# A change to a kernel

A Trainium2 kernel in raw Bass. Each change is traced through the code before it is run; then its result is given, and at the end why.

## The inputs

From the reference program:

~~~python
kernel_name = 'mk_seq_preln_d2_jaxref_r8_d0d6a0'
~~~

The reference program's inputs, by name, type and shape:

~~~text
L0_attn_x: float32 [2, 1024, 128]
L0_attn_w_qkv: float32 [128, 384]
L0_attn_w_proj: float32 [128, 128]
L0_attn_b_proj: float32 [128]
L0_ffn_w_gate: float32 [352, 128]
L0_ffn_w_up: float32 [352, 128]
L0_ffn_w_down: float32 [128, 352]
L1_attn_Wq: float32 [6, 128, 128]
L1_attn_bq: float32 [6, 128]
L1_attn_Wk: float32 [6, 128, 128]
L1_attn_bk: float32 [6, 128]
L1_attn_Wv: float32 [6, 128, 128]
L1_attn_bv: float32 [6, 128]
L1_attn_Wo: float32 [6, 128, 128]
L1_attn_bo: float32 [6, 128]
L1_attn_W1: float32 [6, 128, 512]
L1_attn_b1: float32 [6, 512]
L1_attn_W2: float32 [6, 512, 128]
L1_attn_b2: float32 [6, 128]
L1_attn_ln1_g: float32 [6, 128]
L1_attn_ln1_b: float32 [6, 128]
L1_attn_ln2_g: float32 [6, 128]
L1_attn_ln2_b: float32 [6, 128]
L1_attn_lnf_g: float32 [128]
L1_attn_lnf_b: float32 [128]
L1_ffn_W1: float32 [128, 512]
L1_ffn_b1: float32 [512]
L1_ffn_W2: float32 [512, 128]
L1_ffn_b2: float32 [128]
~~~

## The kernel

This version passes the check below. Parts that the changes do not touch are left out, as marked.

~~~python
from contextlib import ExitStack
import concourse.bass as bass
from concourse import mybir
F32 = mybir.dt.float32
BF16 = mybir.dt.bfloat16
I32 = mybir.dt.int32
ACT = mybir.ActivationFunctionType
ALU = mybir.AluOpType
AX = mybir.AxisListType
P = 128
D = 128
B, S = 2, 1024
H, HD = 16, 8
NB = S // P
NT = B * NB
CH = 512
TC = CH // P
NC = NT // TC
CB = NC // B
HG = 4
NG = H // HG
VW = HD + 1
VT = H * VW
NP = 3
R_PAIR = NP * NP * HD
NBIT = 10
R_A = R_PAIR + NBIT
R_B = R_A + NP
PBUF = 3
PIECE = 256
LAG = 2
LAYERS = 6
HID = 512
NHID = HID // P
FF0 = 352
QB = 16
EPS = 1e-5
SCALE = float(HD) ** -0.5
GRID_UP = (5.0, 3.5, 2.5)
GRID_LOW = (0.25, 0.75, 1.25, 1.75)
def groups_of(sparse):
    groups, bundles = [], []
    for r in range(NB):
        halves = [0, 1] if (r == 0 or not sparse) else [None]
        for half in halves:
            width = CH if half is not None else P * (1 << (3 - bin(r).count("1")))
            per = CH // width
            first = len(groups)
            for h in range(0, HG, per):
                groups.append((r, half, list(range(h, h + per)), width))
            bundles.append((r, half, width, first, len(groups) - first))
    return groups, bundles
def blocks(ap, r, half):
    if half is not None:
        return ap[:, half * CH:(half + 1) * CH]
    v = ap.rearrange("p (a b c t) -> p a b c t", a=2, b=2, c=2)
    return {1: lambda: v[:, :, :, 0, :], 2: lambda: v[:, :, 0, :, :], 4: lambda: v[:, 0, :, :, :],
            3: lambda: v[:, :, 0, 0, :], 5: lambda: v[:, 0, :, 0, :], 6: lambda: v[:, 0, 0, :, :],
            7: lambda: v[:, 0, 0, 0, :]}[r]()
def out_parts(r, half, width):
    if half is not None:
        return [(half, 0, width)]
    if r & 4:
        return [(0, 0, width)]
    return [(0, 0, width // 2), (1, width // 2, width // 2)]
def bank_cols(ap, r, half):
    if half is not None:
        return ap
    v = ap.rearrange("p (b c t) -> p b c t", b=2, c=2)
    return {0: lambda: v, 1: lambda: v[:, :, 0, :], 2: lambda: v[:, 0, :, :],
            3: lambda: v[:, 0, 0, :]}[r & 3]()
def products_of(bundles, groups_n):
# ... lines 73 to 85 left out
    return at
def piece_cols(ap, r, half, piece):
    if piece is None:
        return bank_cols(ap, r, half)
    x, w = piece
    if half is not None:
        return ap[:, x:x + w]
    v = bank_cols(ap, r, half)
    if r & 3 == 0:
        return ap[:, x:x + w]
    if w == 2 * P:
        return v
    return v[:, x // P:x // P + 1, :]
class Half:
    def __init__(self, off, reg=None):
        self.off, self.reg, self.b = off, reg, off % B
    def __add__(self, d):
        return Half(self.off + d, self.reg)
    def wait(self, eng, s, n, per):
        n += self.off * per
        if self.reg is None:
            if n > 0:
                eng.wait_ge(s, n)
        else:
            assert n > 0, (s, n)
            eng.wait_ge(s, self.reg * (B * per) + n)
class Attn:
    def __init__(self, sem, tag, sparse, halves):
        self.sparse, self.halves = sparse, halves
        self.groups, self.bundles = groups_of(sparse)
        self.n = len(self.groups)
        self.nb = len(self.bundles)
        self.steps = NG * self.n
        self.products = products_of(self.bundles, self.n)
        self.lead = self.n + (7 if sparse else 10)
        self.post = self.lead + LAG + 4
        self.drain = self.post + JOBS_END
        self.bundle_of = {}
        for k, (_, _, _, first, cnt) in enumerate(self.bundles):
            for g in range(first, first + cnt):
                self.bundle_of[g] = (k, g - first)
        def s(name):
            return sem(f"{tag}_{name}")
        self.ht_filled, self.ht_ready = s("ht_filled"), s("ht_ready")
        self.qk_filled, self.qk_evac = s("qk_filled"), s("qk_evac")
        self.qk_res, self.qk_mid, self.qk_split = s("qk_res"), s("qk_mid"), s("qk_split")
        self.q_written, self.k_written = s("q_written"), s("k_written")
        self.stack = [s(f"stack{i}") for i in range(NG)]
        self.v_filled, self.v_evac = s("v_filled"), s("v_evac")
        self.a_scored, self.a_reduced = s("a_scored"), s("a_reduced")
        self.mx = s("mx")
        self.mt_filled, self.mt_evac = s("mt_filled"), s("mt_evac")
        self.m_written, self.m_loaded = s("m_written"), s("m_loaded")
        self.b_scored, self.b_exped = s("b_scored"), s("b_exped")
        self.av_done = s("av_done")
        self.o_evac = s("o_evac")
        self.ot_filled, self.ot_read = s("ot_filled"), s("ot_read")
        self.rec, self.at_ready = s("rec"), s("at_ready")
        self.aht_filled, self.aht_ready = s("aht_filled"), s("aht_ready")
        self.wo_filled, self.res = s("wo_filled"), s("res")
        self.hb_step = s("hb_step")
        if not sparse:
            return
        self.bqs = s("bqs")
        self.em_ready = s("em_ready")
        self.u_step = s("u_step")
        self.vm_filled, self.vm_scaled, self.vm_added = s("vm_filled"), s("vm_scaled"), s("vm_added")
    def alive(self, half):
        return half.reg is not None or 0 <= half.off < self.halves
    def at(self, half, u, lag):
        x = u - lag
        if x < 0:
            half, x = half + -1, x + self.steps
        return (half, *divmod(x, self.n)) if self.alive(half) and 0 <= x < self.steps else (None, 0, -1)
    def unit_end(self, half, u, lag):
        half, g, n = self.at(half, u, lag + 1)
        return (half, g) if half is not None and n == self.n - 1 else (None, 0)
JOBS = {
# ... lines 164 to 167 left out
JOBS_END = 27
MXN = 6
def build(nc, io):
    ctx = ExitStack()
    with ctx:
        def sb(name, shape, dt=F32):
            return ctx.enter_context(nc.sbuf_tensor(name, shape, dt))
        def sem(name):
            return ctx.enter_context(nc.semaphore(name))
        X = sb("X", [P, NT, D])
        N = sb("N", [P, NT, D])
        HB = sb("HB", [P, NT, D])
        HT = sb("HT", [P, NT * P])
        QS = sb("QS", [P, NG, HG, S], BF16)
        KS = sb("KS", [P, NG, HG, S], BF16)
        V = sb("V", [P, NT * VT + 32])
        VU = sb("VU", [P, B, NB, VT])
        PB = sb("PB", [P, PBUF, HG * CH])
        OT = sb("OT", [P, S])
        ON = sb("ON", [P, NT, H, VW])
        PQ = sb("PQ", [P, NP, S], BF16)
        PK = sb("PK", [P, NP, S], BF16)
# ... lines 190 to 192 left out
        negm = sb("negm", [P, P])
        floors = sb("floors", [P, 2, NB])
        pos = HT[:, NB * D:2 * NB * D].rearrange("p (t d) -> p t d", d=D)
        wE = sb("wE", [P, 3, D])
        cE = sb("cE", [P, 4])
        rE = sb("rE", [P, 4, D])
        wL = sb("wL", [P, D + 2 * HID])
        cL = sb("cL", [P, 2 + NHID])
        rL = sb("rL", [P, 3, D])
        bqs = sb("bqs", [P, 1])
        mx = sb("mx", [P, 2, HG, NB])
        mxb = sb("mxb", [P, 2, HG, NB])
        mres = sb("mres", [P, HG, NB])
        mp = sb("mp", [P, NP, HG, NB], BF16)
        mt = sb("mt", [NP * HG * NB, P], BF16)
        emx = sb("emx", [P, 2, HG, NB])
        em = sb("em", [P, B, NG, HG, NB])
        rec = sb("rec", [P, NT, H])
        bst = sb("bst", [P, 2, TC, 6])
        mv = sb("mv", [P, NT, 2])
        vareps = sb("vareps", [P, NT])
        rstd = sb("rstd", [P, NT])
        mhalf = sb("mhalf", [P, NT])
        rider = sb("rider", [P, 2 * NC])
        vmt = sb("vmt", [P, 3 * VT])
        x32 = sb("x32", [P, 2, CH])
        FF = sb("FF", [P, CB, NHID, CH])
        def psum(name):
            return ctx.enter_context(nc.psum_tensor(name, [P, 2, CH], F32))
        pA, pB, pO, pG = psum("pA"), psum("pB"), psum("pO"), psum("pG")
        scq = nc.dram_tensor("scq", (B, NP, NP, P, S), BF16, kind="Internal").ap()
        sck = nc.dram_tensor("sck", (B, NP, P, S), BF16, kind="Internal").ap()
        scm = nc.dram_tensor("scm", (B, NG, NP, HG * S), BF16, kind="Internal").ap()
        A0 = Attn(sem, "a0", False, B)
        A1 = Attn(sem, "a1", True, B * LAYERS)
        x_in = sem("x_in")
        consts_in = sem("consts_in")
        made = sem("made")
        mask_in = sem("mask_in")
        wE_in, wL_in = sem("wE_in"), sem("wL_in")
        class LN:
            def __init__(self, sems, before=0):
                self.st, self.ag, self.ve, self.rs, self.ready = sems
                self.off = before * NC
        def ln_sems(tag):
            return [sem(f"{tag}_{k}") for k in ("stats", "aggr", "vareps", "rstd", "ready")]
        ln_outer = ln_sems("ln")
        lnA, lnB, lnC, lnF, lnD = (LN(ln_outer, k) for k in range(5))
        ln1, ln2 = LN(ln_sems("ln1")), LN(ln_sems("ln2"))
        def ln_wait(eng, s, ln, c, half):
            if half is None:
                eng.wait_ge(s, ln.off + c + 1)
            else:
                half.wait(eng, s, c % CB + 1, CB)
        def ln_stats(v, ln, src, c, half=None, wait_col=0):
            for i in range(TC):
                ins = v.bn_stats(bst[:, c % 2, i, :], src[:, TC * c + i, :])
            ins.then_inc(ln.st, 1)
            ln_wait(v, ln.st, ln, c, half)
            if half is not None:
                v.memset(rider[:, wait_col + c:wait_col + c + 1], 0.0)
            for i in range(TC):
                ins = v.bn_aggr(mv[:, TC * c + i, :], bst[:, c % 2, i, :])
            ins.then_inc(ln.ag, 1)
            ln_wait(v, ln.ag, ln, c, half)
            v.tensor_scalar(vareps[:, TC * c:TC * c + TC], mv[:, TC * c:TC * c + TC, 1], EPS, None,
                            ALU.add).then_inc(ln.ve, 1)
        def ln_norm(v, ln, src, dst, c, half=None, ready=None):
            ln_wait(v, ln.rs, ln, c, half)
            for i in range(TC):
                t = TC * c + i
                ins = v.tensor_scalar(dst[:, t, :], src[:, t, :], mv[:, t, 0:1], rstd[:, t:t + 1],
                                      ALU.subtract, ALU.mult)
            ins.then_inc(ln.ready if ready is None else ready, 1)
        def ln_pow(g, ln, c, half=None):
            ln_wait(g, ln.ve, ln, c, half)
            a = slice(TC * c, TC * c + TC)
            g.tensor_tensor(rstd[:, a], vareps[:, a], mhalf[:, a], ALU.pow).then_inc(ln.rs, 1)
        VM_TILES = [(0, 3), (3, 3), (6, 2)]
        VMN = len(VM_TILES)
        FN = CB * (NHID + 1)
        def transposes(pe, src, c):
            for i in range(TC):
                ins = pe.transpose(pG[:, c % 2, i * P:(i + 1) * P], src[:, TC * c + i, :], ident[:, :])
            return ins
        def pe_job(pe, a, half, name, ready, last):
            chunks = range(CB * half.b, CB * half.b + CB)
            hw = half.wait
            if name == "ht":
                hw(pe, ready, CB, CB)
                last()
                for c in chunks:
                    transposes(pe, N, c).then_inc(a.ht_filled, 1)
                return lambda: hw(pe, a.ht_ready, CB, CB)
            if name in ("qk0", "qk1"):
                j = int(name[2])
                hw(pe, a.ht_ready, CB, CB)
                last()
                for k in range(2):
                    c = chunks[j]
                    pe.matmul(pG[:, k, :], wE[:, k, :], HT[:, c * CH:(c + 1) * CH], start=True, stop=True)\
                        .then_inc(a.qk_filled, 1)
                return lambda: hw(pe, a.qk_evac, 2 * j + 2, 2 * CB)
            if name == "v":
                hw(pe, a.ht_ready, CB, CB)
                last()
                for c in chunks:
                    for i in range(TC):
                        t = TC * c + i
# ... lines 302 to 305 left out
            if name in ("vm01", "vm2"):
# ... lines 307 to 309 left out
                for z in zs:
                    i0, cnt = VM_TILES[z]
                    for k in range(cnt):
                        out = pG[:, z % 2, k * VT:(k + 1) * VT]
                        pe.matmul(out, ones[:, :], VU[:, half.b, NB - 1, :], start=True, stop=False)
                        ins = pe.matmul(out, negm[:, :], VU[:, half.b, NB - 1 - i0 - k, :], start=False, stop=True)
                    ins.then_inc(a.vm_filled, 1)
                return lambda: hw(pe, a.vm_scaled, zs[-1] + 1, VMN)
            if name == "aht":
                hw(pe, a.at_ready, CB, CB)
                last()
                for c in chunks:
                    transposes(pe, N, c).then_inc(a.aht_filled, 1)
                return lambda: hw(pe, a.aht_ready, CB, CB)
            if name in ("wo0", "wo1"):
                j = int(name[2])
                hw(pe, a.aht_ready, CB, CB)
                last()
                c = chunks[j]
                for i in range(TC):
                    t = TC * c + i
                    ins = pe.matmul(pG[:, c % 2, i * P:(i + 1) * P], HT[:, t * P:(t + 1) * P], wL[:, 0:D],
                                    start=True, stop=True)
                ins.then_inc(a.wo_filled, 1)
                return last if j == 0 else lambda: hw(pe, a.res, CB, CB)
            if name == "ft":
                hw(pe, ln1.ready, CB, CB)
                last()
                for c in chunks:
                    transposes(pe, N, c).then_inc(F1.ht_filled, 1)
                return lambda: hw(pe, F1.ht_ready, CB, CB)
# ... lines 341 to 362 left out
        def job_of(a, engine, half, u):
            j = u - a.post
            name = JOBS[engine].get(j)
            if name is None:
                return None, None
            if j >= JOBS_END:
                return (half + 1, name) if a.alive(half + 1) else (None, None)
            if not a.sparse and name[:2] not in ("ah", "wo", "di", "re"):
                return None, None
            return (half + -1, name) if a.alive(half + -1) else (None, None)
        def pe_half(pe, a, half, steps, ready, last):
            for u in range(steps):
                h, g, n = a.at(half, u, 0)
# ... lines 376 to 439 left out
        def buffer_of(a, half, g, k):
            assert half.reg is None or B * NG * a.nb % PBUF == 0
            return ((half.off * NG + g) * a.nb + k) % PBUF
        def act_job(act, a, half, name):
            chunks = range(CB * half.b, CB * half.b + CB)
            hw = half.wait
            def to_ht(filled, ready, scale, bias):
                for j, c in enumerate(chunks):
                    hw(act, filled, j + 1, CB)
                    act.activation(HT[:, c * CH:(c + 1) * CH], pG[:, c % 2, :], ACT.Identity, scale=scale, bias=bias)\
                        .then_inc(ready, 1)
            if name == "ht":
                if a.sparse:
# ... lines 453 to 517 left out
        def dve_job(v, a, half, name):
# ... lines 519 to 543 left out
            elif name in ("vm01", "vm2"):
                hw(v, a.em_ready, NG, NG)
                hw(v, a.ot_read, 2 * NG, 2 * NG)
                for z in ((0, 1) if name == "vm01" else (2,)):
# ... lines 548 to 555 left out
                    v.tensor_tensor(tmp, pG[:, z % 2, 0:cnt * VT].rearrange("p (t h w) -> p t h w", t=cnt, w=VW),
                                    scl, ALU.mult).then_inc(a.vm_scaled, 1)
                    hw(v, a.vm_scaled, z + 1, VMN)
                    v.tensor_tensor(on, on, tmp, ALU.add).then_inc(a.vm_added, 1)
            elif name == "div":
                if a.sparse:
# ... lines 562 to 572 left out
            elif name in ("res0", "res1"):
# ... lines 574 to 579 left out
                v.tensor_tensor(dst[:, ts, :], pG[:, c % 2, :].rearrange("p (t d) -> p t d", t=TC),
                                HB[:, ts, :], ALU.add).then_inc(a.res, 1)
                if a.sparse:
                    hw(v, a.res, j + 1, CB)
# ... lines 584 to 587 left out
            elif name in ("out0", "out1"):
# ... lines 589 to 593 left out
                v.tensor_tensor(N[:, ts, :], pG[:, c % 2, :].rearrange("p (t d) -> p t d", t=TC), HB[:, ts, :],
                                ALU.add).then_inc(F1.out, 1)
                hw(v, F1.out, j + 1, CB)
                ln_stats(v, ln2, N, c, half, NC)
            else:
                ln_norm(v, ln2, N, N, chunks[int(name[4])], half, ln_in)
        def dve_half(v, a, half, steps):
            for u in range(steps):
                h, g, n = a.at(half, u, 0)
                if h is not None:
                    r, cols, heads, width = a.groups[n]
                    h.wait(v, a.a_scored, u + 1, a.steps)
                    if n == 0:
                        h.wait(v, a.mx, MXN * (g - 1), MXN * NG)
                        if a.sparse:
                            h.wait(v, a.em_ready, g - 1, NG)
                    dst = (mxb if cols == 1 else mx)[:, g % 2, heads[0]:heads[-1] + 1, r]
                    v.tensor_reduce(dst, pA[:, u % 2, :].rearrange("p (h w) -> p h w", w=width), AX.X, ALU.max)\
                        .then_inc(a.a_reduced, 1)
                    if n == a.n - 1:
                        m, e = mx[:, g % 2, :, :], emx[:, g % 2, :, :]
                        def mxw(i):
                            h.wait(v, a.mx, MXN * g + i, MXN * NG)
                        h.wait(v, a.a_reduced, u + 1, a.steps)
                        if a.sparse:
                            v.tensor_tensor(m[:, :, 0], m[:, :, 0], mxb[:, g % 2, :, 0], ALU.max)\
                                .then_inc(a.mx, 1)
                        else:
                            v.tensor_tensor(m, m, mxb[:, g % 2, :, :], ALU.max).then_inc(a.mx, 1)
                        mxw(1)
                        if a.sparse:
                            v.tensor_tensor(e, m, floors[:, 1:2, :].to_broadcast([P, HG, NB]), ALU.max)
                            v.tensor_tensor(m, m, floors[:, 0:1, :].to_broadcast([P, HG, NB]), ALU.max)\
                                .then_inc(a.mx, 1)
                        else:
                            v.tensor_copy(e, m).then_inc(a.mx, 1)
                        mxw(2)
                        h.wait(v, a.mt_filled, g, NG)
                        v.tensor_scalar(mp[:, 0, :, :], m, -1.0, None, ALU.mult).then_inc(a.mx, 1)
                        mxw(3)
                        v.scalar_tensor_tensor(mres[:, :, :], m, -1.0, mp[:, 0, :, :], ALU.mult, ALU.subtract)\
                            .then_inc(a.mx, 1)
                        mxw(4)
                        v.tensor_copy(mp[:, 1, :, :], mres[:, :, :]).then_inc(a.mx, 1)
                        mxw(5)
                        v.tensor_tensor(mp[:, 2, :, :], mres[:, :, :], mp[:, 1, :, :], ALU.subtract)\
                            .then_inc(a.mx, 1)
                h, name = job_of(a, "dve", half, u)
                if h is not None:
                    dve_job(v, a, h, name)
        def pool_residual(g, half, step, ready, gam, bet, bias):
            ts = slice(half.b * NB, half.b * NB + NB)
            def rows(ap):
                return ap.unsqueeze(1).to_broadcast([P, NB, D])
            half.wait(g, ready, CB, CB)
            if half.b == 0:
                g.tensor_tensor(bet, bet, bias, ALU.add)
            g.tensor_tensor(HB[:, ts, :], N[:, ts, :], rows(gam), ALU.mult).then_inc(step, 1)
            half.wait(g, step, 1, 2)
            g.tensor_tensor(HB[:, ts, :], HB[:, ts, :], rows(bet), ALU.add).then_inc(step, 1)
        def pool_early(g, half):
            a = A1
            wait_early(g, half)
            pool_residual(g, half, a.hb_step, ln_in, rE[:, 0, :], rE[:, 1, :], rE[:, 3, :])
            half.wait(g, a.v_evac, CB, CB)
            b = half.b
            (half + -1).wait(g, a.u_step, 4, 4)
            vb = V[:, b * NB * VT:(b + 1) * NB * VT].rearrange("p (x k w) -> p x k w", k=2, w=VT)
            ub = VU[:, b, :, :]
            q = ub.rearrange("p (x k) w -> p x k w", k=2)
            g.tensor_tensor(q[:, :, 1, :], vb[:, :, 1, :], vb[:, :, 0, :], ALU.add).then_inc(a.u_step, 1)
            g.tensor_copy(q[:, :, 0, :], vb[:, :, 0, :]).then_inc(a.u_step, 1)
            for bit in (1, 2):
                half.wait(g, a.u_step, bit + 1, 4)
                q = ub.rearrange("p (x k y) w -> p x k (y w)", k=2, y=1 << bit)
                g.tensor_tensor(q[:, :, 1, :], q[:, :, 1, :], q[:, :, 0, :], ALU.add).then_inc(a.u_step, 1)
        def pool_late(g, half):
            for c in range(CB):
                ln_pow(g, ln1, CB * half.b + c, half)
            wait_late(g, half)
            pool_residual(g, half, hb2, ln1.ready, rL[:, 0, :], rL[:, 1, :], rL[:, 2, :])
            for c in range(CB):
                ln_pow(g, ln2, CB * half.b + c, half)
        def load_stack(sp, a, half, g):
            (half + -1).wait(sp, a.b_scored, (g + 1) * a.n, a.steps)
            hs = slice(HG * g, HG * (g + 1))
            q = scq[half.b].rearrange("i j (d h) t -> (i j d) h t", h=H)
            k = sck[half.b].rearrange("j (d h) t -> (j d) h t", h=H)
            sp.dma_start(QS[0:R_PAIR, g, :, :], q[:, hs, :]).then_inc(a.stack[g], 16)
            for i in range(NP):
                sp.dma_start(KS[i * NP * HD:(i + 1) * NP * HD, g, :, :], k[:, hs, :]).then_inc(a.stack[g], 16)
        def write_parts(sp, a, half):
            b = half.b
            half.wait(sp, a.qk_split, 2 * CB, 2 * CB)
            for j in range(NP):
                sp.dma_start(scq[b, :, j].rearrange("i p t -> p i t"), PQ[:, :, :]).then_inc(a.q_written, 16)
            sp.dma_start(sck[b].rearrange("j p t -> p j t"), PK[:, :, :]).then_inc(a.k_written, 16)
            half.wait(sp, a.q_written, 48, 48)
            half.wait(sp, a.k_written, 16, 16)
        def move_max(sp, a, half, g):
            scr = scm[half.b, g]
            half.wait(sp, a.mt_evac, g + 1, NG)
            sp.dma_start(scr.rearrange("a (x t) -> (a x) t", t=P), mt[:, :]).then_inc(a.m_written, 16)
            half.wait(sp, a.m_written, 16 * (g + 1), 16 * NG)
            sp.dma_start(QS[R_A:R_B, g, :, :].rearrange("p h t -> p (h t)"), scr).then_inc(a.m_loaded, 16)
        def sp_half(sp, a, half, between=None):
            cur, prev, nxt = a.alive(half), a.alive(half + -1), a.alive(half + 1)
            if prev:
                move_max(sp, a, half + -1, NG - 1)
            if cur:
                load_stack(sp, a, half, 2)
                move_max(sp, a, half, 0)
                load_stack(sp, a, half, 3)
                move_max(sp, a, half, 1)
            if between is not None:
                between()
            if cur:
                move_max(sp, a, half, 2)
            if nxt:
                write_parts(sp, a, half + 1)
                load_stack(sp, a, half + 1, 0)
                load_stack(sp, a, half + 1, 1)
        def sp_first(sp, a):
            write_parts(sp, a, Half(0))
            for g in range(2):
                load_stack(sp, a, Half(0), g)
        FFN = []
        for c in range(NC + 1):
            if c < NC:
                FFN += [("hid", c, m) for m in range(NHID)]
            if c >= 1:
                FFN.append(("out", c - 1, 0))
        class Ffn:
            def __init__(self, tag):
                self.ht_filled, self.ht_ready = sem(f"{tag}_ht_filled"), sem(f"{tag}_ht_ready")
                self.filled = sem(f"{tag}_filled")
                self.hid = sem(f"{tag}_hid")
                self.out = sem(f"{tag}_out")
        def ffn_count(upto, kind):
            return sum(1 for u in FFN[:upto] if u[0] == kind)
        def pe_ffn(pe, f, ready, off, w1, w2):
            for z, (kind, c, m) in enumerate(FFN):
                if kind == "hid" and m == 0:
                    pe.wait_ge(ready, off + c + 1)
                    if c >= 2:
                        pe.wait_ge(f.ht_ready, c - 1)
                    for i in range(TC):
                        ins = pe.transpose(pA[:, c % 2, i * P:(i + 1) * P], N[:, TC * c + i, :], ident[:, :])
                    ins.then_inc(f.ht_filled, 1)
                    pe.wait_ge(f.ht_ready, c + 1)
                if z >= 2:
                    k2 = FFN[z - 2][0]
                    pe.wait_ge(f.hid if k2 == "hid" else f.out, ffn_count(z - 1, k2))
                if kind == "hid":
                    pe.matmul(pG[:, z % 2, :], w1[:, m * P:(m + 1) * P], HT[:, c * CH:(c + 1) * CH],
                              start=True, stop=True).then_inc(f.filled, 1)
                else:
                    pe.wait_ge(f.hid, NHID * (c + 1))
                    for i in range(TC):
                        for k in range(NHID):
                            ins = pe.matmul(pG[:, z % 2, i * P:(i + 1) * P], FF[:, c % 2, k, i * P:(i + 1) * P],
                                            w2[:, k * D:(k + 1) * D], start=(k == 0), stop=(k == NHID - 1))
                    ins.then_inc(f.filled, 1)
        def act_ffn(act, f, func, b1):
            for z, (kind, c, m) in enumerate(FFN):
                if kind != "hid":
                    continue
                if m == 0:
                    act.wait_ge(f.ht_filled, c + 1)
                    act.activation(HT[:, c * CH:(c + 1) * CH], pA[:, c % 2, :], ACT.Identity).then_inc(f.ht_ready, 1)
                act.wait_ge(f.filled, z + 1)
                act.activation(FF[:, c % 2, m, :], pG[:, z % 2, :], func, bias=b1[:, m:m + 1]).then_inc(f.hid, 1)
        class Chain:
            def __init__(self, eng, s):
                self.eng, self.s, self.n = eng, s, 0
            def __call__(self, ins):
                self.n += 1
                ins.then_inc(self.s, 1)
                self.eng.wait_ge(self.s, self.n)
        def quantise(v, link, x, scr):
            t, big, sc, rs = scr
            nb = x.shape[1] // QB
            def split(ap):
                return ap.rearrange("p (b k) -> p b k", k=QB)
            def wide(s):
                return s.unsqueeze(2).to_broadcast([P, nb, QB])
            link(v.tensor_reduce(sc, split(x), AX.X, ALU.max, apply_absolute_value=True))
            link(v.tensor_scalar(sc, sc, 1.0 / 6.0, 1e-12, ALU.mult, ALU.max))
            link(v.reciprocal(rs, sc))
            link(v.tensor_scalar(rs, rs, 1.0 - 2.0 ** -22, None, ALU.mult))
            link(v.tensor_tensor(split(t), split(x), wide(rs), ALU.mult))
            link(v.tensor_scalar(big.bitcast(I32), t.bitcast(I32), 0x7f800000, None, ALU.bitwise_and))
            link(v.tensor_scalar(big, big, 1.0, 1.5 * 2.0 ** 22, ALU.max, ALU.mult))
            link(v.tensor_tensor(t, t, big, ALU.add))
            link(v.tensor_tensor(t, t, big, ALU.subtract))
            link(v.tensor_tensor(split(x), split(t), wide(sc), ALU.mult))
        Q_STEPS = 10
        QC = TC * FF0
# ... lines 792 to 802 left out
        GU = [pG, pO]
        KT = [P, P, FF0 - 2 * P]
# ... lines 805 to 811 left out
        WT = [(0, c, k) for c in range(2) for k in range(3)] + [(1, 0, k) for k in range(3)]
        def pe_fp4(pe):
            pe.wait_ge(quant, Q_STEPS)
            pe.wait_ge(A0.res, NC)
            for z, (down, c, k) in enumerate(WT):
# ... lines 817 to 819 left out
                if down:
                    src, m, n = wn[:, 6 * P + P * k:6 * P + P * k + rows], rows, P
                    pe.transpose(pG[0:m, z % 2, 0:P], src, ident[:, :]).then_inc(wt_filled, 1)
                else:
                    src = wn[0:rows, (3 * c + k) * P:(3 * c + k + 1) * P]
                    pe.transpose(pG[:, z % 2, 0:rows], src, ident[0:rows, 0:rows]).then_inc(wt_filled, 1)
            for c in range(NC):
                pe.wait_ge(quant, Q_STEPS * (2 + c // (NC // B)))
# ... lines 828 to 864 left out
        def act_fp4(act):
# ... lines 866 to 878 left out
            for c in range(NC + 1):
# ... lines 880 to 888 left out
                for k in range(3):
# ... lines 890 to 893 left out
                    act.activation(hidt[0:KT[k], k * CH:(k + 1) * CH], pA[0:KT[k], z % 2, :], ACT.Identity)\
                        .then_inc(h0_ready, 1)
        def dve_fp4_rows(v, link, b):
            chunks = range(CB * b, CB * b + CB)
            for c in chunks:
                ln_stats(v, lnB, X, c)
            for c in chunks:
                ln_norm(v, lnB, X, N, c)
            v.wait_ge(lnB.ready, lnB.off + CB * (b + 1))
            x = N[:, b * NB:(b + 1) * NB, :].rearrange("p t d -> p (t d)")
            n = NB * D
            quantise(v, link, x, [FFw[:, W0 + n * i:W0 + n * (i + 1)] for i in range(2)] +
                     [FFw[:, W0 + 2 * n + n // QB * i:W0 + 2 * n + n // QB * (i + 1)] for i in range(2)])
        def dve_fp4(v, link):
            def add_down(d):
                v.wait_ge(dn_filled, d + 1)
                ts = slice(TC * d, TC * (d + 1))
                v.tensor_tensor(X[:, ts, :], pB[:, d % 2, :].rearrange("p (t d) -> p t d", t=TC), X[:, ts, :],
                                ALU.add).then_inc(dn_added, 1)
            for c in range(NC):
                if c >= 2:
                    v.wait_ge(h0_filled, 3 * (c - 1))
                for i in range(TC):
                    t = TC * c + i
                    v.wait_ge(gu_silu, t + 1)
                    v.tensor_tensor(hid[c % 2][:, i * FF0:(i + 1) * FF0], silu[:, t % 2, :], GU[t % 2][:, 1, 0:FF0],
                                    ALU.mult).then_inc(gu_done, 1)
                v.wait_ge(gu_done, TC * (c + 1))
                quantise(v, link, hid[c % 2], scr_big + [s[:, 0:QC // QB] for s in scr_s])
# ... lines 923 to 925 left out
        ln_in = sem("ln_in")
        F1 = Ffn("f1")
        FD = Ffn("fd")
        hb2 = sem("hb2")
        lnf_step = sem("lnf_step")
        out_sem = sem("out_sem")
        c0_in, tail_in, pos_in = sem("c0_in"), sem("tail_in"), sem("pos_in")
        cD = sb("cD", [P, NHID])
        rD = sb("rD", [P, 3, D])
        def wait_layer(eng, s, half):
            n = 48 * (half.off // B + 1)
            eng.wait_ge(s, n if half.reg is None else half.reg * 48 + n)
        def wait_early(eng, half):
            wait_layer(eng, wE_in, half)
        def wait_late(eng, half):
            wait_layer(eng, wL_in, half)
        block = ctx.enter_context(nc.Block())
        @block.sync
        def _(sp):
            sp.dma_start(X[:, :, :], io["x"].rearrange("(t p) d -> p t d", p=P)).then_inc(x_in, 16)
            for dst, src in ((ident[:, :], io["ident"]), (identb[:, :], io["identb"]), (negm[:, :], io["negm"]),
                             (floors[:, :, :], io["floors"])):
                sp.dma_start(dst, src).then_inc(consts_in, 16)
            sp.dma_start(wE[:, :, :], io["w0"][:, 0:3 * D].rearrange("p (a d) -> p a d", a=3)).then_inc(c0_in, 16)
            sp.dma_start(wL[:, 0:D], io["w0"][:, 3 * D:4 * D]).then_inc(c0_in, 16)
            sp.dma_start(rE[:, 0, :], io["b0"].partition_broadcast(P)).then_inc(c0_in, 16)
            def all_stacks(ap, rows):
                return ap.rearrange("p a b c -> p (a b) c"), rows.unsqueeze(1).to_broadcast(
                    [ap.shape[0], NG * HG, S])
            sp.dma_start(*all_stacks(KS[R_PAIR:R_B, :, :, :], io["kbits"])).then_inc(consts_in, 16)
            sp.dma_start(*all_stacks(QS[R_PAIR:R_A, :, :, :], io["qzero"])).then_inc(consts_in, 16)
# ... lines 957 to 966 left out
            sp.wait_ge(A0.res, NC)
            sp.dma_start(rD[:, :, :], io["rD"].partition_broadcast(P)).then_inc(tail_in, 16)
            for dst, src in ((wE[:, :, :], io["wE"][0].rearrange("p (a d) -> p a d", a=3)), (cE[:, :], io["cE"][0]),
                             (rE[:, :, :].rearrange("p a d -> p (a d)"), io["rE"][0].partition_broadcast(P))):
                sp.dma_start(dst, src).then_inc(wE_in, 16)
            sp.wait_ge(dn_filled, NC)
            sp.dma_start(pos, io["pos"].rearrange("(t p) d -> p t d", p=P)).then_inc(pos_in, 16)
            sp.dma_start(*all_stacks(QS[R_PAIR:R_A, :, :, :], io["qbits"])).then_inc(mask_in, 16)
            def late_weights(layer):
                at = slice(0, 1) if layer is None else bass.ds(layer + 1, 1)
                for dst, src in ((wL[:, :], io["wL"]), (cL[:, :], io["cL"])):
                    sp.dma_start(dst, src[at, :, :].rearrange("o p n -> (o p) n")).then_inc(wL_in, 16)
                sp.dma_start(rL[:, :, :].rearrange("p a d -> p (a d)"),
                             io["rL"][at, :].rearrange("o n -> (o n)").partition_broadcast(P)).then_inc(wL_in, 16)
            def early_weights(half, at):
                half.wait(sp, A1.v_evac, CB, CB)
                half.wait(sp, A1.hb_step, 2, 2)
                for dst, src in ((wE[:, :, :].rearrange("p a d -> p (a d)"), io["wE"]), (cE[:, :], io["cE"])):
                    sp.dma_start(dst, src[at, :, :].rearrange("o p n -> (o p) n")).then_inc(wE_in, 16)
                sp.dma_start(rE[:, :, :].rearrange("p a d -> p (a d)"),
                             io["rE"][at, :].rearrange("o n -> (o n)").partition_broadcast(P)).then_inc(wE_in, 16)
            late_weights(None)
            sp_first(sp, A1)
            sp_half(sp, A1, Half(0))
            early_weights(Half(1), slice(1, 2))
            with sp.Fori(0, LAYERS - 1) as layer:
                def after_ffn():
                    Half(1, layer).wait(sp, F1.out, CB, CB)
                    Half(1, layer).wait(sp, hb2, 2, 2)
                    late_weights(layer)
                sp_half(sp, A1, Half(1, layer))
                sp_half(sp, A1, Half(2, layer), after_ffn)
                early_weights(Half(3, layer), bass.ds(layer + 2, 1))
            sp_half(sp, A1, Half(B * LAYERS - 1))
            sp_half(sp, A1, Half(B * LAYERS))
            sp.wait_ge(F1.out, CB * B * LAYERS)
            sp.dma_start(wL[:, D:D + 2 * HID], io["wD"]).then_inc(tail_in, 16)
            for c in range(NC):
                sp.wait_ge(FD.out, c + 1)
                sp.dma_start(io["out"][c * CH:(c + 1) * CH, :].rearrange("(t p) d -> p t d", p=P),
                             X[:, TC * c:TC * (c + 1), :]).then_inc(out_sem, 16)
            sp.wait_ge(out_sem, 16 * NC)
        @block.tensor
        def _(pe):
            pe.wait_ge(consts_in, 16 * 6)
            pe.wait_ge(c0_in, 48)
            ready = lnA.ready
            def nothing():
                pass
            def projections(a, last):
                for name in ("ht", "qk0", "qk1", "v"):
                    last = pe_job(pe, a, Half(0), name, ready, last)
                return last
            last = projections(A0, nothing)
            for k in range(B + 1):
                last = pe_half(pe, A0, Half(k), A0.steps if k < B else A0.drain, ready, last)
            last()
            pe_fp4(pe)
            ready = ln_in
            pe.wait_ge(mask_in, 16)
            pe.wait_ge(wE_in, 48)
            last = projections(A1, nothing)
            last = pe_half(pe, A1, Half(0), A1.steps, ready, last)
            with pe.Fori(0, LAYERS - 1) as layer:
                for k in (1, 2):
                    half = Half(k, layer)
                    if k == 1:
                        wait_late(pe, half)
                        wait_early(pe, half + 1)
                    pe_half(pe, A1, half, A1.steps, ready, lambda: (half + -1).wait(pe, A1.ot_read, 4, 2 * NG))
            half = Half(B * LAYERS - 1)
            wait_late(pe, half)
            last = pe_half(pe, A1, half, A1.steps, ready, lambda: (half + -1).wait(pe, A1.ot_read, 4, 2 * NG))
            last = pe_half(pe, A1, half + 1, A1.drain, ready, last)
            pe.wait_ge(tail_in, 32)
            pe_ffn(pe, FD, lnD.ready, lnD.off, wL[:, D:D + HID], wL[:, D + HID:D + 2 * HID])
        @block.scalar
        def _(act):
            def projections(a):
                for name in ("ht", "qk0", "qk1"):
                    act_job(act, a, Half(0), name)
            projections(A0)
            for k in range(B + 1):
                act_half(act, A0, Half(k), A0.steps if k < B else A0.drain)
            act_fp4(act)
            act.wait_ge(wE_in, 48)
            act.wait_ge(A1.bqs, 1)
            projections(A1)
            act_half(act, A1, Half(0), A1.steps)
            with act.Fori(0, LAYERS - 1) as layer:
                for k in (1, 2):
                    half = Half(k, layer)
                    if k == 1:
                        wait_late(act, half)
                        wait_early(act, half + 1)
                    act_half(act, A1, half, A1.steps)
            half = Half(B * LAYERS - 1)
            wait_late(act, half)
            act_half(act, A1, half, A1.steps)
            act_half(act, A1, half + 1, A1.drain)
            act_ffn(act, FD, ACT.Relu, cD[:, :])
        @block.gpsimd
        def _(g):
            def rows(ap, n=NT):
                return ap.unsqueeze(1).to_broadcast([P, n, D])
            g.wait_ge(made, 1)
            for c in range(NC):
                ln_pow(g, lnA, c)
            g.wait_ge(x_in, 16)
            g.wait_ge(c0_in, 48)
            g.tensor_tensor(HB[:, :, :], X[:, :, :], rows(rE[:, 0, :]), ALU.add).then_inc(A0.hb_step, 2 * B)
            for c in range(NC):
                ln_pow(g, lnB, c)
            for c in range(NC):
                ln_pow(g, lnC, c)
            pool_early(g, Half(0))
            pool_early(g, Half(1))
            with g.Fori(0, LAYERS - 1) as layer:
                for k in (0, 1):
                    pool_late(g, Half(k, layer))
                    pool_early(g, Half(k + 2, layer))
            for k in (0, 1):
                pool_late(g, Half(B * (LAYERS - 1) + k))
            for ln in (lnF, lnD):
                for c in range(NC):
                    ln_pow(g, ln, c)
        @block.vector
        def _(v):
            v.memset(mhalf[:, :], -0.5).then_inc(made, 1)
            v.memset(wn[:, 2 * P:3 * P], 0.0).then_inc(zeroed, 1)
            v.memset(wn[:, 5 * P:6 * P], 0.0).then_inc(zeroed, 1)
            v.wait_ge(x_in, 16)
            for c in range(NC):
                ln_stats(v, lnA, X, c)
                if c:
                    ln_norm(v, lnA, X, N, c - 1)
            ln_norm(v, lnA, X, N, NC - 1)
            v.memset(V[:, :], 1.0)
            v.memset(ones[:, :], 1.0)
            def projections(a):
                for name in ("split0", "split1", "v"):
                    dve_job(v, a, Half(0), name)
            projections(A0)
            v.wait_ge(w0_in, 96)
            link = Chain(v, quant)
            quantise(v, link, wn, [FFw[:, W0 * (i + 1):W0 * (i + 2)] for i in range(2)] +
                     [FFw[:, 3 * W0 + W0 // QB * i:3 * W0 + W0 // QB * (i + 1)] for i in range(2)])
            for k in range(B):
                dve_half(v, A0, Half(k), A0.steps)
            v.wait_ge(A0.res, CB)
            dve_fp4_rows(v, link, 0)
            dve_half(v, A0, Half(B), A0.drain)
            v.wait_ge(A0.res, NC)
            dve_fp4_rows(v, link, 1)
            dve_fp4(v, link)
            v.wait_ge(dn_added, NC)
            def encoder_input(b):
                chunks = range(CB * b, CB * b + CB)
                for c in chunks:
                    ln_stats(v, lnC, X, c)
                for c in chunks:
                    ln_norm(v, lnC, X, N, c)
                v.wait_ge(lnC.ready, lnC.off + CB * (b + 1))
                nb = N[:, b * NB:(b + 1) * NB, :]
                v.tensor_tensor(nb, nb, pos, ALU.add).then_inc(ln_in, CB)
            v.wait_ge(pos_in, 16)
            encoder_input(0)
            v.wait_ge(wE_in, 48)
            v.tensor_scalar(bqs[:, :], cE[:, 0:1], SCALE, None, ALU.mult).then_inc(A1.bqs, 1)
            projections(A1)
            encoder_input(1)
            dve_half(v, A1, Half(0), A1.steps)
            with v.Fori(0, LAYERS - 1) as layer:
                for k in (1, 2):
                    half = Half(k, layer)
                    if k == 1:
                        wait_early(v, half + 1)
                        v.tensor_scalar(bqs[:, :], cE[:, 0:1], SCALE, None, ALU.mult).then_inc(A1.bqs, 1)
                    dve_half(v, A1, half, A1.steps)
            dve_half(v, A1, Half(B * LAYERS - 1), A1.steps)
            dve_half(v, A1, Half(B * LAYERS), A1.drain)
            link = Chain(v, lnf_step)
            v.wait_ge(wE_in, 48 * (LAYERS + 1))
            v.wait_ge(ln_in, NC * (LAYERS + 1))
            def row(ap):
                return ap.unsqueeze(1).to_broadcast([P, NT, D])
            link(v.tensor_tensor(N[:, :, :], N[:, :, :], row(rE[:, 0, :]), ALU.mult))
            link(v.tensor_tensor(N[:, :, :], N[:, :, :], row(rE[:, 1, :]), ALU.add))
            for c in range(NC):
                ln_stats(v, lnF, N, c)
                if c:
                    ln_norm(v, lnF, N, N, c - 1)
            ln_norm(v, lnF, N, N, NC - 1)
            v.wait_ge(lnF.ready, lnF.off + NC)
            v.wait_ge(tail_in, 16)
            link(v.tensor_tensor(N[:, :, :], N[:, :, :], row(rD[:, 0, :]), ALU.mult))
            link(v.tensor_tensor(N[:, :, :], N[:, :, :], row(rD[:, 1, :]), ALU.add))
            link(v.tensor_tensor(X[:, :, :], X[:, :, :], N[:, :, :], ALU.add))
            for c in range(NC):
                ln_stats(v, lnD, X, c)
                if c:
                    ln_norm(v, lnD, X, N, c - 1)
            ln_norm(v, lnD, X, N, NC - 1)
            v.wait_ge(lnD.ready, lnD.off + NC)
            link(v.tensor_tensor(X[:, :, :], X[:, :, :], row(rD[:, 2, :]), ALU.add))
            for c in range(NC):
                ts = slice(TC * c, TC * (c + 1))
                z = FFN.index(("out", c, 0))
                v.wait_ge(FD.filled, z + 1)
                v.tensor_tensor(X[:, ts, :], pG[:, z % 2, :].rearrange("p (t d) -> p t d", t=TC), X[:, ts, :],
                                ALU.add).then_inc(FD.out, 1)
def kernel(**inputs):
    import numpy as np
    import concourse.bacc as bacc
    from concourse.bass_utils import run_bass_kernel_spmd as run
    f32 = np.float32
    g = {k: np.ascontiguousarray(v) for k, v in inputs.items()}
    import ml_dtypes
    bf = ml_dtypes.bfloat16
    def dh(w):
        return w.reshape(w.shape[:-1] + (H, HD)).swapaxes(-1, -2).reshape(w.shape)
    at = np.arange(S)
    bits = ((at[None, :] >> np.arange(NBIT)[:, None]) & 1).astype(f32)
    low = np.arange(P)
    negm = -((low[:, None] & low[None, :]) == 0).astype(f32)
    big = f32(2.0 ** 60)
    floors = np.zeros((P, 2, NB), f32)
    floors[0, 0, 0], floors[0, 1, 0] = -big, big
    level = np.frexp((at + 1).astype(np.float64))[1] - 1
    coord = (at >> level) / 2.0 ** level
    div = np.exp(np.arange(0, D, 2, dtype=np.float64) * -(np.log(10000.0) / D))
    ang = at[:, None].astype(np.float64) * div[None, :]
    pos = np.zeros((S, D), f32)
    pos[:, 0::2] = (np.sin(ang) * coord[:, None]).astype(f32)
    pos[:, 1::2] = (np.cos(ang) * coord[:, None]).astype(f32)
    w0 = g["L0_attn_w_qkv"]
    one, zero = np.ones((1, D), f32), np.zeros((1, D), f32)
    gin = np.concatenate([one, g["L1_attn_ln2_g"]])
    bin_ = np.concatenate([zero, g["L1_attn_ln2_b"]])
    def pad(w):
        return np.concatenate([w, w[:1]])
    def cols(*ws):
        return np.ascontiguousarray(np.stack(ws, -1))
    arrays = {
# ... lines 1211 to 1220 left out
        "cE": cols(pad(dh(g["L1_attn_bq"])), pad(dh(g["L1_attn_bk"])), gin, bin_),
        "rE": np.concatenate([gin, bin_, pad(g["L1_attn_bv"]), pad(g["L1_attn_bo"])], 1),
        "wL": np.concatenate([g["L1_attn_Wo"], g["L1_attn_W1"],
                              g["L1_attn_W2"].reshape(LAYERS, NHID, P, D).swapaxes(1, 2).reshape(LAYERS, P, HID)], 2),
        "cL": np.concatenate([cols(g["L1_attn_ln1_g"], g["L1_attn_ln1_b"]),
                              g["L1_attn_b1"].reshape(LAYERS, NHID, P).swapaxes(1, 2)], 2),
        "rL": np.concatenate([g["L1_attn_ln1_g"], g["L1_attn_ln1_b"], g["L1_attn_b2"]], 1),
        "wD": np.concatenate([g["L1_ffn_W1"], g["L1_ffn_W2"].reshape(NHID, P, D).swapaxes(0, 1).reshape(P, HID)], 1),
        "cD": g["L1_ffn_b1"].reshape(NHID, P).T,
        "rD": np.concatenate([g["L1_attn_lnf_g"], g["L1_attn_lnf_b"], g["L1_ffn_b2"]]),
    }
    arrays = {k: np.ascontiguousarray(v) for k, v in arrays.items()}
    nc = bacc.Bacc("TRN2", target_bir_lowering=False, num_devices=1)
    io = {k: nc.dram_tensor("in_" + k, v.shape, mybir.dt.from_np(v.dtype), kind="ExternalInput").ap()
          for k, v in arrays.items()}
    io["out"] = nc.dram_tensor("out", (B * S, D), F32, kind="ExternalOutput").ap()
# ... lines 1237 to 1241 left out
~~~

## The check

Each version is built for the chip and then run in the instruction-level simulator with its race detector on. The run must end, and the outputs must be finite and agree with the reference within bounds. A version can fail by a data race, a semaphore race, a deadlock, NaN or inf, wrong values, a read of memory that it has not written, or a refusal by the build. The simulator fills memory that was never written with NaN and refuses most reads of bytes that still belong to an earlier tile.

## Change 1, to the kernel above

~~~diff
--- before.py
+++ after.py
@@ -233,11 +233,12 @@
         class LN:
             def __init__(self, sems, before=0):
                 self.st, self.ag, self.ve, self.rs, self.ready = sems
-                self.off = before * NC
+                self.off = int(before * NC)
         def ln_sems(tag):
             return [sem(f"{tag}_{k}") for k in ("stats", "aggr", "vareps", "rstd", "ready")]
         ln_outer = ln_sems("ln")
-        lnA, lnB, lnC, lnF, lnD = (LN(ln_outer, k) for k in range(5))
+        lnA, lnB, lnC = (LN(ln_outer, k) for k in range(3))
+        lnF, lnD = ([LN(ln_outer, 3 + (b + k) * CB / NC) for b in range(B)] for k in range(2))
         ln1, ln2 = LN(ln_sems("ln1")), LN(ln_sems("ln2"))
         def ln_wait(eng, s, ln, c, half):
             if half is None:
@@ -731,10 +732,10 @@
                 self.out = sem(f"{tag}_out")
         def ffn_count(upto, kind):
             return sum(1 for u in FFN[:upto] if u[0] == kind)
-        def pe_ffn(pe, f, ready, off, w1, w2):
+        def pe_ffn(pe, f, ln, w1, w2):
             for z, (kind, c, m) in enumerate(FFN):
                 if kind == "hid" and m == 0:
-                    pe.wait_ge(ready, off + c + 1)
+                    pe.wait_ge(ln[c // CB].ready, ln[c // CB].off + c + 1)
                     if c >= 2:
                         pe.wait_ge(f.ht_ready, c - 1)
                     for i in range(TC):
@@ -1039,7 +1040,7 @@
             last = pe_half(pe, A1, half, A1.steps, ready, lambda: (half + -1).wait(pe, A1.ot_read, 4, 2 * NG))
             last = pe_half(pe, A1, half + 1, A1.drain, ready, last)
             pe.wait_ge(tail_in, 32)
-            pe_ffn(pe, FD, lnD.ready, lnD.off, wL[:, D:D + HID], wL[:, D + HID:D + 2 * HID])
+            pe_ffn(pe, FD, lnD, wL[:, D:D + HID], wL[:, D + HID:D + 2 * HID])
         @block.scalar
         def _(act):
             def projections(a):
@@ -1087,9 +1088,10 @@
                     pool_early(g, Half(k + 2, layer))
             for k in (0, 1):
                 pool_late(g, Half(B * (LAYERS - 1) + k))
-            for ln in (lnF, lnD):
-                for c in range(NC):
-                    ln_pow(g, ln, c)
+            for b in range(B):
+                for ln in (lnF[b], lnD[b]):
+                    for c in range(CB * b, CB * b + CB):
+                        ln_pow(g, ln, c)
         @block.vector
         def _(v):
             v.memset(mhalf[:, :], -0.5).then_inc(made, 1)
@@ -1144,31 +1146,32 @@
                         v.tensor_scalar(bqs[:, :], cE[:, 0:1], SCALE, None, ALU.mult).then_inc(A1.bqs, 1)
                     dve_half(v, A1, half, A1.steps)
             dve_half(v, A1, Half(B * LAYERS - 1), A1.steps)
+            link_end = Chain(v, lnf_step)
+            v.wait_ge(wE_in, 48 * (LAYERS + 1))
+            v.wait_ge(tail_in, 16)
+            def encoder_output(b):
+                chunks = range(CB * b, CB * b + CB)
+                n, x = (y[:, b * NB:(b + 1) * NB, :] for y in (N, X))
+                def row(ap):
+                    return ap.unsqueeze(1).to_broadcast([P, NB, D])
+                def norm(ln, src):
+                    for c in chunks:
+                        ln_stats(v, ln, src, c)
+                    for c in chunks:
+                        ln_norm(v, ln, src, N, c)
+                    v.wait_ge(ln.ready, ln.off + CB * (b + 1))
+                v.wait_ge(ln_in, CB * (B * LAYERS + b + 1))
+                link_end(v.tensor_tensor(n, n, row(rE[:, 0, :]), ALU.mult))
+                link_end(v.tensor_tensor(n, n, row(rE[:, 1, :]), ALU.add))
+                norm(lnF[b], N)
+                link_end(v.tensor_tensor(n, n, row(rD[:, 0, :]), ALU.mult))
+                link_end(v.tensor_tensor(n, n, row(rD[:, 1, :]), ALU.add))
+                link_end(v.tensor_tensor(x, x, n, ALU.add))
+                norm(lnD[b], X)
+                link_end(v.tensor_tensor(x, x, row(rD[:, 2, :]), ALU.add))
+            encoder_output(0)
             dve_half(v, A1, Half(B * LAYERS), A1.drain)
-            link = Chain(v, lnf_step)
-            v.wait_ge(wE_in, 48 * (LAYERS + 1))
-            v.wait_ge(ln_in, NC * (LAYERS + 1))
-            def row(ap):
-                return ap.unsqueeze(1).to_broadcast([P, NT, D])
-            link(v.tensor_tensor(N[:, :, :], N[:, :, :], row(rE[:, 0, :]), ALU.mult))
-            link(v.tensor_tensor(N[:, :, :], N[:, :, :], row(rE[:, 1, :]), ALU.add))
-            for c in range(NC):
-                ln_stats(v, lnF, N, c)
-                if c:
-                    ln_norm(v, lnF, N, N, c - 1)
-            ln_norm(v, lnF, N, N, NC - 1)
-            v.wait_ge(lnF.ready, lnF.off + NC)
-            v.wait_ge(tail_in, 16)
-            link(v.tensor_tensor(N[:, :, :], N[:, :, :], row(rD[:, 0, :]), ALU.mult))
-            link(v.tensor_tensor(N[:, :, :], N[:, :, :], row(rD[:, 1, :]), ALU.add))
-            link(v.tensor_tensor(X[:, :, :], X[:, :, :], N[:, :, :], ALU.add))
-            for c in range(NC):
-                ln_stats(v, lnD, X, c)
-                if c:
-                    ln_norm(v, lnD, X, N, c - 1)
-            ln_norm(v, lnD, X, N, NC - 1)
-            v.wait_ge(lnD.ready, lnD.off + NC)
-            link(v.tensor_tensor(X[:, :, :], X[:, :, :], row(rD[:, 2, :]), ALU.add))
+            encoder_output(1)
             for c in range(NC):
                 ts = slice(TC * c, TC * (c + 1))
                 z = FFN.index(("out", c, 0))
~~~

### Trace

1. The diff, in order.
   - `LN.off` becomes `int(before * NC)`.
   - `lnF` and `lnD` become lists of one `LN` per batch half, on the shared `ln_outer` semaphores.
   - `pe_ffn` takes the list and waits on `ln[c // CB]`. Its call passes `lnD`.
   - Pool: the final `ln_pow` loop is reordered to half 0's lnF and lnD, then half 1's.
   - DVE: the tail becomes `encoder_output(b)` on N, X, rE, rD, bst, mv, vareps, rstd and `lnf_step`. `encoder_output(0)` stands before the drain `dve_half(v, A1, Half(B * LAYERS), A1.drain)`, and `encoder_output(1)` after it. The `wE_in` and `tail_in` waits move ahead of both.

2. Do the offsets still count correctly? NC = 4 and CB = 2, so CB / NC = 0.5.
   - lnF[0]: before 3.0, off 12. lnF[1]: 3.5, off 14. lnD[0]: 3.5, off 14. lnD[1]: 4.0, off 16.
   - With `ln.off + c + 1` and absolute c: lnF[0] waits 13, 14; lnD[0] waits 15, 16; lnF[1] (c = 2, 3) waits 17, 18; lnD[1] waits 19, 20.
   - That is the order of DVE increments, and Pool's new loop follows the same order. The shared equal offset of lnF[1] and lnD[0] is harmless, since their c differ.
   - Closing waits `ln.off + CB * (b + 1)` give 14, 16, 18, 20, which match.

3. PE: for c = 0..3 the wait is 14+1, 14+2, 16+3, 16+4 = 15, 16, 19, 20, the ready counts of lnD. `ffn` slots are unaltered. This closes.

4. `ln_in`: the two `encoder_input` calls add CB each, giving 4. Each of the 12 half-layers adds 2 through `ln_norm(..., half, ln_in)`. Half 10 is the eleventh, so its finish gives 4 + 22 = 26, and `CB * (B * LAYERS + 0 + 1)` = 26. For b = 1 it is 28, the old `NC * (LAYERS + 1)`.
   Are half 10's jobs finished by DVE's program before `encoder_output(0)`? For A1, groups number 8 for r = 0, 12 for r = 1, 2, 4, 6 for r = 3, 5, 6 and 1 for r = 7: n = 27, steps = 108. lead = 34, post = 40, drain = 67. All j below 27 fit within 108 steps, and `job_of` returns `half + -1` there, so half 10's jobs run inside `dve_half(Half(11), A1.steps)`. The wait can be met.

5. `wE_in` needs 48 * 7 = 336. Loads: the first, `early_weights(Half(1))`, and five in the loop: 7. The last one waits on half 11's `v_evac` and `hb_step`, neither of which needs the DVE tail. The final `pool_early` is half 11 with b = 1, so `bet` in rE is not rewritten after the last load. `tail_in` at 16 needs the rD load, issued after `A0.res`. The wD load adds to it only after F1.out reaches 24, which needs DVE's drain, so at the new place only rD can meet the wait.

6. Memory in `encoder_output(0)`: N and X tiles 0..7, mv/vareps/rstd columns 0..7, bst slots 0 and 1. The drain works on half 11, chunks 2 and 3. `ln_stats` waits `ln.ag` before moving on, so bst is free when reused. `ln.ready` is waited before lnD rewrites mv and before Pool can see lnD's `ve` and rewrite rstd. Each `link_end` waits on `lnf_step`, which closes DVE's read-after-write; the Trainium skill states that same-engine order alone does not make such a read safe.

7. Can Pool answer lnF[0] at the place where DVE now asks for it? DVE, in `norm(lnF[0], N)`, runs `ln_stats` for c = 0, 1 (`ln.ve` reaches 14), then `ln_norm` begins with `ln_wait(v, ln.rs, ln, c, half)`: `rs >= 12 + 0 + 1` = 13. After lnA, lnB and lnC, `rs` stands at 12. The thirteenth increment comes only from Pool's `ln_pow(g, lnF[0], 0)`.

8. Pool's program before that point is unaltered:
   `for k in (0, 1): pool_late(g, Half(B * (LAYERS - 1) + k))`, which is half 10 and then half 11. The new `for b in range(B)` loop follows both.
   - `pool_late(Half(10))` can finish: DVE has run half 10's jobs (step 4).
   - `pool_late(Half(11))` starts with `ln_pow(g, ln1, 2, half)`: `ln_wait(g, ln1.ve, ...)` calls `half.wait(eng, s, c % CB + 1, CB)` = 1 + 11 * 2 = 23.
   - `ln1.ve` holds 2 per finished half; after half 10 it is 22. The 23rd increment is half 11's ln1 statistics on DVE.

9. Where does DVE issue half 11's ln1 statistics? The body of the res job and the JOBS table are partly left out, so the exact step is unseen. `job_of` nevertheless bounds it: it returns only `half + -1` or `half + 1`, never `half`. Half 11's jobs with j < 27 are therefore in `dve_half(Half(12), A1.drain)`. A job with j >= 27 would put them in half 10's loop, before half 11's scores exist, while the residual needs half 11's attention (`wo0`/`wo1` wait on `aht_ready`, `aht` on `at_ready`). So they lie in the drain, and the drain stands after `encoder_output(0)` in DVE's stream.

10. The cycle: DVE sits in `encoder_output(0)` at `rs >= 13`. Pool sits in `pool_late(Half(11))` at `ln1.ve >= 23`. The increment to 23 stands behind DVE's wait in program order, and the increment to 13 stands behind Pool's wait in program order. Does any other engine increment either? `ln.rs` is incremented only in `ln_pow` on Pool, and `ln.ve` only in `ln_stats` on DVE. In the former code DVE ran the whole drain first, so Pool had passed half 11 before lnF was asked for.

11. Weighing: offsets, `ln_in` counts, PE waits and buffers all close. The wait cycle between DVE and Pool depends on no timing; both streams block on every schedule, after the loops and before any output DMA. No earlier fault was found. The forecast is a deadlock.

Verdict before the run: it deadlocks (chance of passing: 3 in 100).

### Result

The version deadlocked.

~~~text
DeadlockException: Deadlock detected!
simulate(): machine quiescent with 47 timeline(s) still parked — deadlock:
  core 0 I-10917: parked on SemWait { wait: SyncWait { sync_type: semaphore, id: 174, ant_name: Some("a1_vm_scaled"), wait_mode: sem_ge_imm, wait_value: Some(35), wait_reg: None }, receive_overhead_ns: 29 }
  core 0 I-15450: parked on SemWait { wait: SyncWait { sync_type: semaphore, id: 165, ant_name: Some("a1_aht_filled"), wait_mode: sem_ge_imm, wait_value: Some(23), wait_reg: None }, receive_overhead_ns: 8 }
[cut]
~~~

## Trying a fix

Steps 7 to 10 found this cycle. `a1_vm_scaled` at 35 = 11 * 3 + 2 is the wait after half 11's `vm01`, and `a1_aht_filled` at 23 = 11 * 2 + 1 is its `aht`: drain work stuck behind `encoder_output(0)`. Pool must serve `lnF[0]` and `lnD[0]` before `pool_late` of half 11.

~~~diff
--- before.py
+++ after.py
@@ -1087,7 +1087,6 @@
                     pool_late(g, Half(k, layer))
                     pool_early(g, Half(k + 2, layer))
-            for k in (0, 1):
-                pool_late(g, Half(B * (LAYERS - 1) + k))
             for b in range(B):
+                pool_late(g, Half(B * (LAYERS - 1) + b))
                 for ln in (lnF[b], lnD[b]):
                     for c in range(CB * b, CB * b + CB):
~~~

Pool now follows DVE's order: half 10's late work, `rs` 13 to 16, half 11's late work, `rs` 17 to 20. No count changes, and half 10's results do not need half 11's late work. The risk is a hazard the deadlock hid, in N, X, `bst` or `mv` beside the drain through a left-out line; the printed accesses are split by half or ordered by waits, so a pass is likely. Chance of passing: 90 in 100.

The patched version passed the check.

The pass confirms the cure: no wait, count or tile access changed, only Pool's order. It adds no order beyond need, because half 11's ln1 statistics already follow `encoder_output(0)` on VectorE, and it gives up no part of the change. No hazard hidden by the deadlock showed in the check; the patched version was not run on a chip. Placing both parked waits in half 11's jobs leaned partly on left-out lines and is likely.

## Why change 1 failed

Each engine's stream runs in program order, and in the printed code only `ln_pow` on Pool increments `rs` and only `ln_stats` on VectorE increments `ve`. Where VectorE waits for one block's `rs` before it issues a later block's statistics, Pool must therefore answer the first block before it waits for the later one. Before the change, the drain preceded every lnF statistic. A chip would hang too (not run); the Trainium skill's guide "Debugging Trainium Hangs" lists unsatisfiable semaphore waits as a cause.

The trace in hindsight. Steps 7 to 10 decided the case and hold. The recount agrees on the offsets 12, 14, 14, 16, on 27 groups, 108 steps and drain 67, and on `ln_in` 26 and 28.

Step 9 rested on the left-out JOBS table and res body, and bounded them through `job_of`; the parked waits fit that placement. Step 5's remark that `v_evac` does not need the DVE tail also leaned on left-out job placement. The patched version's pass supports it, since its `wE_in` wait at 336 was met before the tail began. The trace named no second fault, and the check of the patched version showed none.

To carry over. When work on one engine is moved ahead of a block it used to follow, and it waits on a helper engine, check that the helper's own program reaches the answering instruction without first waiting on the block that was passed over.
